# A change to a kernel

A Trainium2 kernel in Tile for eight cores. Each change is traced through the code before it is run; then its result is given, and at the end why.

## The inputs

From the reference program:

~~~python
kernel_name = 'mk_xattn_ffn_d1_seqx_r4_6728f7'
~~~

The reference program's inputs, by name, type and shape, before any split over the cores:

~~~text
x: bfloat16 [4, 1024, 256]
ctx_1024: bfloat16 [4, 64, 256]
L0_xattn_Wq: bfloat16 [256, 256]
L0_xattn_bq: bfloat16 [256]
L0_xattn_Wk: bfloat16 [256, 256]
L0_xattn_bk: bfloat16 [256]
L0_xattn_Wv: bfloat16 [256, 256]
L0_xattn_bv: bfloat16 [256]
L0_ffn_gate_w: bfloat16 [256, 8]
L0_ffn_w1: bfloat16 [8, 256, 1024]
L0_ffn_w2: bfloat16 [8, 1024, 256]
~~~

## The kernel

This version passes the check below. Lines that stand in the diff are not repeated here, as marked.

~~~python
import concourse.bass as bass
from concourse import mybir
from concourse.libnrt import PhysicalAddress, get_dma_mask_from_physical, logical_to_physical_core_id
from concourse.masks import make_identity, make_upper_triangular
BF = mybir.dt.bfloat16
F32 = mybir.dt.float32
U32 = mybir.dt.uint32
# ... lines 8 to 14 stand in the diff
    return {
        "x": (batch, "hbm", None),
        "ctx_1024": (batch, None, None),
        "L0_ffn_w1": ("hbm", None, None),
        "L0_ffn_w2": ("hbm", None, None),
    }
def phys_of(arm, rank):
    return logical_to_physical_core_id(arm.logical - arm.logical % 8 + rank, arm.node_id_4 & 1, trn_type="TRN2")
def send(cc, arm, rank, src, dst, sem):
    ph = phys_of(arm, rank)
    pa = PhysicalAddress.from_phys(ph)
    mask = get_dma_mask_from_physical(arm.pa.phys, ph)
    return bass.RemoteDMATransfer(
        dma_engine_mask=mask, src=src, dst=bass.Dst(dst, rid=pa.rid, pnc=pa.pnc, write_sem=sem.sem)
    )
def engines_between(arm, a, b):
    return bin(get_dma_mask_from_physical(phys_of(arm, a), phys_of(arm, b))).count("1")
def kernel(tc, ins, outs):
    nc = tc.nc
    V, S, G, PE = nc.vector, nc.scalar, nc.gpsimd, nc.tensor
    out = outs[0]
    with (
        tc.sbuf_pool(name="sb", bufs=1) as sb,
        tc.sbuf_pool(name="rot", bufs=2) as rot,
        tc.psum_pool(name="ps", bufs=1) as ps,
        tc.tile_pool(name="dram", bufs=1, space=bass.MemoryType.DRAM) as dram,
    ):
        def wbank(shape, dtype=F32, name="w"):
            return ps.tile(shape, dtype, name=name, tag="w", bufs=5)
        S.preload_act_table_set("natural_log_exp_and_others")
        xs = sb.tile([128, 4, 256], BF, name="xs")
        wk = sb.tile([128, 2, 256], BF, name="wk")
        wq = sb.tile([128, 2, 256], BF, name="wq")
        wv = sb.tile([128, 2, 256], BF, name="wv")
        ctx = sb.tile([64, 256], BF, name="ctx")
        gw = sb.tile([128, 2, 8], BF, name="gw")
        brow = sb.tile([1, 2, 256], BF, name="brow")
# ... lines 52 to 88 stand in the diff
        V.memset(wide[:], 1.0)
        ones = wide[:, 0:128]
        par = nc.vector.partition_id() % 2
        sel = sb.tile([128, 2], F32, name="sel")
        V.memset(sel[:, 0:1], 0.0)
        V.memset(sel[:, 1:2], 1.0)
        epst = sb.tile([128, 1], F32, name="epst")
        V.memset(epst[:], EPS)
        mean_w = sb.tile([128, 128], BF, name="mean_w")
        V.memset(mean_w[:], 1.0 / 256)
        hcol = sb.tile([128, 2], F32, name="hcol")
        V.tensor_copy(out=hcol[:, 1:2], in_=sel[:, bass.ds(par, 1)])
# ... lines 101 to 130 stand in the diff
            for k in range(2):
                PE.matmul(p[:], lhsT=wk[:, k, 128 * m : 128 * m + 128], rhs=wq[:, k], start=k == 0, stop=k == 1)
            S.copy(out=gT[:, m], in_=p[:])
        ctxT = sb.tile([128, 2, 64], BF, name="ctxT")
        p = wbank([128, 2, 64], BF, "p_ctxT")
# ... lines 136 to 148 stand in the diff
        p = wbank([128, 2], name="p_b")
        for i in range(2):
# ... lines 151 to 177 stand in the diff
            for k in range(2):
                PE.matmul(p[:, m : m + 1], lhsT=wk[:, k, 128 * m : 128 * m + 128], rhs=bq[k], start=k == 0, stop=k == 1)
        for k in range(2):
            PE.matmul(p[:, 2:10], lhsT=mean_w[:], rhs=grel[:, k], start=k == 0, stop=k == 1)
# ... lines 182 to 192 stand in the diff
        sm = sb.tile([128, 4], F32, name="sm")
        rs = sb.tile([128, 4], F32, name="rs")
        wn = sb.tile([128, 4, 64], BF, name="wn")
        a8 = sb.tile([128, 4, 8], F32, name="a8")
        for hf in range(2):
            s = wbank([128, 2, 72], name=f"sc{hf}")
            for i in range(2):
                j = 2 * hf + i
                for k in range(2):
                    PE.matmul(s[:, i], lhsT=xT[:, k, 128 * j : 128 * j + 128], rhs=mext[:, k], start=k == 0, stop=False)
                PE.matmul(s[:, i], lhsT=ones[0:1, :], rhs=rrow[:], start=False, stop=True)
# ... lines 204 to 211 stand in the diff
        p = wbank([128, 2, 8], name="p_h")
        for m in range(2):
            for k in range(2):
                PE.matmul(p[:, m], lhsT=wv[:, k, 128 * m : 128 * m + 128], rhs=mext[:, k, 64:72], start=k == 0, stop=k == 1)
        V.tensor_copy(out=wvT[:, :, 256:264], in_=p[:])
        p = wbank([128, 2], name="p_b")
        for i in range(2):
# ... lines 219 to 227 stand in the diff
            PE.matmul(p[:], lhsT=ctxT[:, k], rhs=wvT[:, k], start=k == 0, stop=False, skip_group_check=True)
# ... lines 229 to 243 stand in the diff
            p = wbank([64, 256], BF, "p_wT")
            for i in range(2):
                PE.transpose(p[:, 128 * i : 128 * i + 128], wn[:, 2 * hf + i], ident[:])
            S.copy(out=wT[:, 256 * hf : 256 * hf + 256], in_=p[:])
        for hf in range(2):
            js = slice(2 * hf, 2 * hf + 2)
            V.tensor_mul(out=a8[:, js], in0=sc[hf][:, :, 64:72], in1=std[:, js].unsqueeze(2).to_broadcast([128, 2, 8]))
        b8 = wbank([128, 4, 8], name="b8")
        for hf in range(2):
            for i in range(2):
                j = 2 * hf + i
                PE.matmul(x1[hf][:, i], lhsT=wT[:, 128 * j : 128 * j + 128], rhs=vext[:, 0:256], start=False, stop=True, skip_group_check=True)
            for i in range(2):
                j = 2 * hf + i
# ... lines 258 to 265 stand in the diff
        xo = sb.tile([128, 4, 256], BF, name="xo")
# ... lines 267 to 298 stand in the diff
        al = [sb.tile([128, 8, 256], BF, name=f"al{i}") for i in range(4)]
        shared = [pkO[:], xo[:]] + [t[:] for t in rp] + [t[:, 1:8] for t in al]
        with tc.collective(replica_groups=[list(range(8))], shared_outs=shared, sems=11) as cc:
            for arm in tc.SwitchCoreId([mybir.EngineType.Pool], n=256):
                r = arm.logical % 8
                cc.remote_dma_fused([send(cc, arm, r ^ 1, pk[:, 1], pkO[:], cc.sems[0])])
                cc.wait_inc(cc.sems[0], 16, acquire=[pkO[:]])
                cc.remote_dma_fused([send(cc, arm, r ^ 1, xm[:], xo[:], cc.sems[1])])
                cc.wait_inc(cc.sems[1], 16, acquire=[xo[:]])
            xD = dram.tile([1024, 256], BF, name="xD")
# ... lines 309 to 342 stand in the diff
            cs = sb.tile([128, ROUNDS], F32, name="cs")
            gb = sb.tile([128, ROUNDS], BF, name="gb")
            tcs = sb.tile([128, ROUNDS], F32, name="tcs")
            bmask = block[:].rearrange("p (e j) -> p e j", e=4)[:, :, 0]
            for r in range(ROUNDS):
                c = slice(r, r + 1)
                V.tensor_scalar(out=junk[:], in0=keys[0][:], scalar1=thr[:, c], scalar2=None, op0=ALU.is_ge, op1=ALU.add, accum_out=cd[:, c])
                S.activation(out=junk2[:], in_=keys[1][:], func=ACT.Sign, scale=-1.0, bias=thr[:, c], accum_out=cs[:, c])
                V.tensor_scalar(out=gb[:, c], in0=cs[:, c], scalar1=0.5, scalar2=cd[:, c], op0=ALU.mult, op1=ALU.is_le)
# ... lines 352 to 357 stand in the diff
                    V.tensor_add(out=tcs[:, c], in0=thr[:, c], in1=cst[:, c])
                    V.scalar_tensor_tensor(out=thr[:, r + 1 : r + 2], in0=jj[:, 0:1], scalar=steps[r], in1=tcs[:, c], op0=ALU.mult, op1=ALU.add)
# ... lines 360 to 385 stand in the diff
                mm(pp[:, 1], ones, rep(hs[:, 0, h], 8))
            mm(pp[:, 1, 4:8], hones[:, 0], rep(hs[:, 1, 0], 4))
            mm(pp[:, 1, 0:4], hones[:, 1], rep(hs[:, 1, 1], 4), stop=True)
            warm(ae[:, 1, 0, 0:1].to_broadcast([128, 128]), 3)
            pos = sb.tile([128, 8, 4], F32, name="pos")
            pos2 = sb.tile([128, 2, 8, 4], F32, name="pos2")
# ... lines 392 to 411 stand in the diff
            ys = [sb.tile([128, 2, 256], BF, name=f"ys{e}") for e in range(4)]
            xgs = [sb.tile([128, 2, 256], BF, name=f"xgs{e}") for e in range(4)]
            pt = [sb.tile([128, 8, 256], BF, name=f"pt{e}") for e in range(4)]
# ... lines 415 to 439 stand in the diff
                            out=xr[e][:, c], out_offset=None, in_=xD[:],
                            in_offset=bass.IndirectOffsetOnAxis(ap=rows[e][:, c : c + 1], axis=0),
                        )
                V.tensor_copy(out=tps[e][:], in_=tp[:, :, 0:1])
            def put_rows(e):
                for c in range(2):
                    G.indirect_dma_start(
                        out=zD[:], out_offset=bass.IndirectOffsetOnAxis(ap=rows[e][:, c : c + 1], axis=0),
                        in_=ys[e][:, c], in_offset=None, compute_op=ALU.add,
                    )
            def gather_transpose(e):
                p = wbank([128, 2, 256], BF, "xgT")
                for c in range(2):
                    for k in range(2):
                        PE.transpose(p[:, k, 128 * c : 128 * c + 128], xr[e][:, c, 128 * k : 128 * k + 128], ident[:])
                V.tensor_copy(out=xgs[e][:], in_=p[:])
            def ffn1(e):
                for q in range(4):
                    hp = wbank([128, 2, 256], name="hp")
                    for m in range(2):
                        hc = 2 * q + m
# ... lines 461 to 468 stand in the diff
                    V.tensor_scalar(out=ys[e][:, c], in0=yp[:], scalar1=tps[e][:, c], scalar2=None, op0=ALU.mult)
            def scatter_rows(e):
                for c in range(2):
                    V.tensor_scalar(out=sct[e - 2][:, c], in0=posr[:, e - 2], scalar1=lcol[:, c : c + 1], scalar2=None, op0=ALU.is_equal)
            obank = [None, None]
            def back(e, dst, tile_, start=False, stop=False):
                for c in range(2):
                    PE.matmul(
                        dst, lhsT=sct[e - 2][:, c, 128 * tile_ : 128 * tile_ + 128], rhs=ys[e][:, c],
                        start=start and c == 0, stop=stop and c == 1, skip_group_check=True,
                    )
# ... lines 480 to 488 stand in the diff
            slot_columns(0)
            ffn2(0)
            gather_transpose(1)
            ffn1(1)
            one_hot(3, V)
            slot_columns(3)
            put_rows(0)
            scatter_rows(2)
            scatter_rows(3)
            gather_transpose(2)
            ffn2(1)
            put_rows(1)
            for h in (1, 0):
                nc.sync.dma_start(out=z[h][:], in_=zD[512 * h : 512 * h + 512].rearrange("(j p) c -> p j c", p=128))
            ffn1(2)
            gather_transpose(3)
            ffn2(2)
            ffn1(3)
            for hf in range(2):
                obank[hf] = wbank([128, 2, 256], name=f"o{hf}")
                for i in range(2):
# ... lines 510 to 522 stand in the diff
                back(3, O(i), 4 + i, stop=True)
                S.copy(out=po[i][:], in_=O(i))
                for arm in tc.SwitchCoreId([mybir.EngineType.Pool], n=256):
                    r = arm.logical % 8
                    cc.remote_dma_fused([send(cc, arm, r ^ 1, po[i][:], rp[i][:], cc.sems[2 + i])], local_sem=cc.sems[10])
                    cc.wait_inc(cc.sems[2 + i], 16, acquire=[rp[i][:]])
            def to_first(i):
                back(3, M(i), i, stop=True)
                V.tensor_add(out=al[i][:, 0], in0=M(i), in1=rp[i][:])
                for arm in tc.SwitchCoreId([mybir.EngineType.Pool], n=256):
                    r = arm.logical % 8
                    n = sum(engines_between(arm, q, 0) for q in range(1, 8))
                    if r:
                        cc.remote_dma_fused([send(cc, arm, 0, al[i][:, 0], al[i][:, r], cc.sems[6 + i])], local_sem=cc.sems[10])
                    else:
                        cc.wait_inc(cc.sems[6 + i], n, acquire=[al[i][:, 1:8]])
            to_peer(0)
            to_peer(2)
            to_first(0)
            to_peer(1)
            to_first(2)
            to_peer(3)
            to_first(1)
            to_first(3)
            for arm in tc.SwitchCoreId([mybir.EngineType.Pool], n=256):
                r = arm.logical % 8
                n = 4 * engines_between(arm, r, r ^ 1)
                if r:
                    n += 4 * engines_between(arm, r, 0)
                cc.wait_inc(cc.sems[10], n, acquire_for_writing=[t[:] for t in po + al], block_collective=True)
            ov = out.rearrange("b s c -> (b s) c").rearrange("(r j p) c -> j p r c", r=8, p=128)
            pid_a = nc.scalar.partition_id()
            nc.scalar.dma_start(out=ov[2], in_=al[2][:], cond=pid_a < 1, cond_hint=True)
            nc.scalar.dma_start(out=ov[3], in_=al[3][:], cond=pid_a < 1, cond_hint=True)
            ordered.__exit__(None, None, None)
            pid_s = nc.sync.partition_id()
            nc.sync.dma_start(out=ov[0], in_=al[0][:], cond=pid_s < 1, cond_hint=True)
            nc.sync.dma_start(out=ov[1], in_=al[1][:], cond=pid_s < 1, cond_hint=True)
~~~

## The check

Each version is built for the chip and then run in the instruction-level simulator with its race detector on. The run must end, and the outputs must be finite and agree with the reference within bounds. A version can fail by a data race, a semaphore race, a deadlock, NaN or inf, wrong values, a read of memory that it has not written, or a refusal by the build. The simulator fills memory that was never written with NaN and refuses most reads of bytes that still belong to an earlier tile. Tile gives a tile its slot at its first write; tiles of one tag take their slots in the order in which the code first writes them, while other ready work may be reordered; a deadlock over slots is found when the kernel is built. The race detector takes semaphore waits and drains, with what follows from them, as order. Queue order serves between TensorE's matmuls and transposes, except in the row-tile case below; on another engine it does not order a compute instruction's write after an earlier compute instruction's read, whatever the distance. It also counts as data races, when nothing orders them, two engines on one PSUM bank and 32-partition quadrant, reads included; two matmuls from different row tiles of one tiling mode into one bank and quadrant; and two Pool instructions in which different Q7 cores both read or both write the same 16 partitions, the cores being counted from each operand's start partition. A wait on an engine's compute instruction covers its earlier compute instructions. Most reads of SBUF or PSUM bytes last written under another tensor's name are refused, padding included.

## Change 1, to the kernel above

~~~diff
--- before.py
+++ after.py
@@ -8,7 +8,7 @@
 ALU = mybir.AluOpType
 ACT = mybir.ActivationFunctionType
 X = mybir.AxisListType.X
-ROUNDS = 4
+ROUNDS = 3
 EPS = 1e-5
 def input_shard_spec():
     batch = ("core_a", "core_b")
@@ -52,37 +52,21 @@
         xv = ins["x"][0].rearrange("(j p) c -> p j c", p=128)
         halves = lambda name: ins[name].rearrange("(k p) d -> p k d", p=128)
         nc.sync.dma_start(out=xs[:, 0:2], in_=xv[:, 0:2])
+        nc.sync.dma_start(out=xs[:, 2:4], in_=xv[:, 2:4])
         nc.sync.dma_start(out=wk[:], in_=halves("L0_xattn_Wk"))
         nc.sync.dma_start(out=wq[:], in_=halves("L0_xattn_Wq"))
-        nc.sync.dma_start(out=xs[:, 2:4], in_=xv[:, 2:4])
         nc.sync.dma_start(out=ctx[:], in_=ins["ctx_1024"][0])
         nc.sync.dma_start(out=wv[:], in_=halves("L0_xattn_Wv"))
+        nc.sync.dma_start(out=brow[:, 1, :], in_=ins["L0_xattn_bv"][:].unsqueeze(0))
+        nc.gpsimd.dma_start(out=gw[:], in_=halves("L0_ffn_gate_w"))
         nc.gpsimd.dma_start(out=brow[:, 0, :], in_=ins["L0_xattn_bq"][:].unsqueeze(0))
-        nc.gpsimd.dma_start(out=gw[:], in_=halves("L0_ffn_gate_w"))
         ident = sb.tile([128, 128], BF, name="ident")
         make_identity(nc, ident[:])
-        nc.gpsimd.dma_start(out=brow[:, 1, :], in_=ins["L0_xattn_bv"][:].unsqueeze(0))
         w1 = [sb.tile([128, 2, 1024], BF, name=f"w1_{e}") for e in range(4)]
         w2 = [sb.tile([128, 8, 256], BF, name=f"w2_{e}") for e in range(4)]
         for e in range(4):
             nc.sync.dma_start(out=w1[e][:], in_=ins["L0_ffn_w1"][e].rearrange("(k p) h -> p k h", p=128))
             nc.sync.dma_start(out=w2[e][:], in_=ins["L0_ffn_w2"][e].rearrange("(k p) c -> p k c", p=128))
-        upper = sb.tile([128, 128], BF, name="upper")
-        make_upper_triangular(nc, upper[:], diag=False)
-        iota = sb.tile([128, 256], BF, name="iota")
-        G.iota(iota[:], [[1, 256]], base=-256, channel_multiplier=0, allow_small_or_imprecise_dtypes=True)
-        lcol = sb.tile([128, 2], F32, name="lcol")
-        G.iota(lcol[:], [[128, 2]], base=-256, channel_multiplier=1, allow_small_or_imprecise_dtypes=True)
-        off = sb.tile([128, 1], F32, name="off")
-        for g in range(4):
-            G.iota(off[32 * g : 32 * g + 32], [[0, 1]], base=0, channel_multiplier=1, allow_small_or_imprecise_dtypes=True)
-        cols = sb.tile([128, 8, 4, 3], BF, name="cols")
-        G.iota(cols[:, :, :, 1], [[128, 8], [0, 4]], base=0, channel_multiplier=0, allow_small_or_imprecise_dtypes=True)
-        G.iota(cols[:, :, :, 2], [[0, 8], [0, 4]], base=0, channel_multiplier=1, allow_small_or_imprecise_dtypes=True)
-        zero = sb.tile([128, 2048], BF, name="zero")
-        G.memset(zero[:], 0.0)
-        zD = dram.tile([1024, 256], BF, name="zD")
-        nc.sync.dma_start(out=zD[:].rearrange("(p j) c -> p (j c)", p=128), in_=zero[:])
         ordered = tc.manual_schedule(engines={mybir.EngineType.PE, mybir.EngineType.Activation, mybir.EngineType.DVE})
         ordered.__enter__()
         wide = sb.tile([128, 512], BF, name="wide")
@@ -101,30 +85,47 @@
         rrow = sb.tile([1, 72], BF, name="rrow")
         V.memset(rrow[:], 0.0)
         V.tensor_scalar(out=hcol[:, 0:1], in0=hcol[:, 1:2], scalar1=-1.0, scalar2=1.0, op0=ALU.mult, op1=ALU.add)
+        block = sb.tile([128, 128], BF, name="block")
+        lo4 = sb.tile([128, 4], F32, name="lo4")
+        hones = sb.tile([128, 2, 128], BF, name="hones")
+        steps = [32.0 ** -(r + 1) for r in range(ROUNDS)]
+        V.memset(lo4[:], -sum(steps))
+        V.memset(block[:], 0.0)
+        for g in range(4):
+            V.memset(block[32 * g : 32 * g + 32, 32 * g : 32 * g + 32], 1.0)
+        for i in range(2):
+            V.tensor_scalar(out=hones[:, i], in0=ones, scalar1=hcol[:, i : i + 1], scalar2=None, op0=ALU.mult)
         heat = ps.tile([128, 512], F32, name="heat", bufs=1)
         def warm(lhsT, n):
             for _ in range(n):
                 PE.matmul(heat[:], lhsT=lhsT, rhs=wide[:], start=True, stop=True)
-        warm(ones, 5)
+        warm(ones, 7)
         st = sb.tile([128, 4, 6], F32, name="st")
         mv = sb.tile([128, 4, 2], F32, name="mv")
         lnv = sb.tile([128, 4], F32, name="lnv")
         rstd = sb.tile([128, 4], F32, name="rstd")
         std = sb.tile([128, 4], F32, name="std")
         xn = sb.tile([128, 4, 256], BF, name="xn")
-        def stats(hf):
-            for j in (2 * hf, 2 * hf + 1):
-                V.bn_stats(out=st[:, j], in_=xs[:, j])
-            for j in (2 * hf, 2 * hf + 1):
-                V.bn_aggr(out=mv[:, j], in_=st[:, j])
+        stat = lambda j: V.bn_stats(out=st[:, j], in_=xs[:, j])
+        aggr = lambda j: V.bn_aggr(out=mv[:, j], in_=st[:, j])
         def rstds(hf):
             js = slice(2 * hf, 2 * hf + 2)
             S.activation(out=lnv[:, js], in_=mv[:, js, 1], func=ACT.Ln, bias=epst[:])
             S.activation(out=rstd[:, js], in_=lnv[:, js], func=ACT.Exp, scale=-0.5)
         def norm(j):
             V.tensor_scalar(out=xn[:, j], in0=xs[:, j], scalar1=mv[:, j, 0:1], scalar2=rstd[:, j : j + 1], op0=ALU.subtract, op1=ALU.mult)
-        stats(0)
+        stat(0)
+        stat(1)
+        stat(2)
+        aggr(0)
+        aggr(1)
+        stat(3)
         rstds(0)
+        aggr(2)
+        aggr(3)
+        norm(0)
+        norm(1)
+        rstds(1)
         gT = sb.tile([128, 2, 256], BF, name="gT")
         for m in range(2):
             p = wbank([128, 256], name="p_gT")
@@ -136,13 +137,26 @@
         for k in range(2):
             PE.transpose(p[:, k], ctx[:, 128 * k : 128 * k + 128], ident[0:64, 0:64])
         S.copy(out=ctxT[:], in_=p[:])
-        stats(1)
-        rstds(1)
+        upper = sb.tile([128, 128], BF, name="upper")
+        make_upper_triangular(nc, upper[:], diag=False)
+        iota = sb.tile([128, 256], BF, name="iota")
+        G.iota(iota[:], [[1, 256]], base=-256, channel_multiplier=0, allow_small_or_imprecise_dtypes=True)
+        lcol = sb.tile([128, 2], F32, name="lcol")
+        G.iota(lcol[:], [[128, 2]], base=-256, channel_multiplier=1, allow_small_or_imprecise_dtypes=True)
+        off = sb.tile([128, 1], F32, name="off")
+        for g in range(4):
+            G.iota(off[32 * g : 32 * g + 32], [[0, 1]], base=0, channel_multiplier=1, allow_small_or_imprecise_dtypes=True)
+        cols = sb.tile([128, 8, 4, 3], BF, name="cols")
+        G.iota(cols[:, :, :, 1], [[128, 8], [0, 4]], base=0, channel_multiplier=0, allow_small_or_imprecise_dtypes=True)
+        G.iota(cols[:, :, :, 2], [[0, 8], [0, 4]], base=0, channel_multiplier=1, allow_small_or_imprecise_dtypes=True)
+        zero = sb.tile([128, 2048], BF, name="zero")
+        G.memset(zero[:], 0.0)
+        zD = dram.tile([1024, 256], BF, name="zD")
+        nc.sync.dma_start(out=zD[:].rearrange("(p j) c -> p (j c)", p=128), in_=zero[:])
         grel = sb.tile([128, 2, 8], BF, name="grel")
         gdif = sb.tile([128, 2, 4], F32, name="gdif")
-        norm(0)
         V.tensor_sub(out=gdif[:], in0=gw[:, :, 4:8], in1=gw[:, :, 0:4])
-        norm(1)
+        norm(2)
         V.scalar_tensor_tensor(out=grel[:, :, 0:4], in0=gdif[:], scalar=hcol[:, 1:2], in1=gw[:, :, 0:4], op0=ALU.mult, op1=ALU.add)
         V.scalar_tensor_tensor(out=grel[:, :, 4:8], in0=gdif[:], scalar=hcol[:, 0:1], in1=gw[:, :, 0:4], op0=ALU.mult, op1=ALU.add)
         bcol = sb.tile([128, 4], BF, name="bcol")
@@ -151,27 +165,21 @@
             PE.matmul(p[:, i : i + 1], lhsT=brow[:, 0, 128 * i : 128 * i + 128], rhs=ones[0:1, 0:1], start=True, stop=True)
         V.tensor_copy(out=bcol[:, 0:2], in_=p[:])
         bq, bv = [[bcol[:, 2 * i + k : 2 * i + k + 1] for k in range(2)] for i in range(2)]
-        norm(2)
         norm(3)
+        xT = sb.tile([128, 2, 512], BF, name="xT")
+        def xpose(hf):
+            p = wbank([128, 2, 256], BF, "p_xT")
+            for j in (2 * hf, 2 * hf + 1):
+                for k in range(2):
+                    PE.transpose(p[:, k, 128 * (j % 2) : 128 * (j % 2) + 128], xn[:, j, 128 * k : 128 * k + 128], ident[:])
+            S.copy(out=xT[:, :, 256 * hf : 256 * hf + 256], in_=p[:])
+        xpose(0)
         mext = sb.tile([128, 2, 72], BF, name="mext")
         p = wbank([128, 2, 64], name="p_m")
         for m in range(2):
             for k in range(2):
                 PE.matmul(p[:, m], lhsT=gT[:, k, 128 * m : 128 * m + 128], rhs=ctxT[:, k], start=k == 0, stop=k == 1)
         S.copy(out=mext[:, :, 0:64], in_=p[:])
-        wvT = sb.tile([128, 2, 264], BF, name="wvT")
-        p_wvT = wbank([128, 2, 256], BF, "p_wvT")
-        for k in range(2):
-            for m in range(2):
-                PE.transpose(p_wvT[:, m, 128 * k : 128 * k + 128], wv[:, k, 128 * m : 128 * m + 128], ident[:])
-        xT = sb.tile([128, 2, 512], BF, name="xT")
-        p_xT = [wbank([128, 2, 256], BF, "p_xT") for _ in range(2)]
-        def xpose(hf):
-            for j in (2 * hf, 2 * hf + 1):
-                for k in range(2):
-                    PE.transpose(p_xT[hf][:, k, 128 * (j % 2) : 128 * (j % 2) + 128], xn[:, j, 128 * k : 128 * k + 128], ident[:])
-        xpose(0)
-        S.copy(out=xT[:, :, 0:256], in_=p_xT[0][:])
         u = sb.tile([128, 2], BF, name="u")
         p = wbank([128, 10], name="p_u")
         for m in range(2):
@@ -182,11 +190,17 @@
         V.tensor_copy(out=u[:], in_=p[:, 0:2])
         V.tensor_sub(out=mext[:, :, 64:72], in0=grel[:], in1=p[:, 2:10].unsqueeze(1).to_broadcast([128, 2, 8]))
         xpose(1)
-        V.tensor_copy(out=xT[:, :, 256:512], in_=p_xT[1][:])
         p = wbank([1, 64], name="p_r")
         for k in range(2):
             PE.matmul(p[:], lhsT=u[:, k : k + 1], rhs=ctxT[:, k], start=k == 0, stop=k == 1)
         S.copy(out=rrow[:, 0:64], in_=p[:])
+        wvT = sb.tile([128, 2, 264], BF, name="wvT")
+        p_wvT = wbank([128, 2, 256], BF, "p_wvT")
+        for k in range(2):
+            for m in range(2):
+                PE.transpose(p_wvT[:, m, 128 * k : 128 * k + 128], wv[:, k, 128 * m : 128 * m + 128], ident[:])
+        V.tensor_copy(out=wvT[:, :, 0:256], in_=p_wvT[:])
+        warm(ident[:], 2)
         sc = []
         nmx = sb.tile([128, 4], F32, name="nmx")
         ex = sb.tile([128, 4, 64], BF, name="ex")
@@ -204,8 +218,6 @@
             sc.append(s)
             js = slice(2 * hf, 2 * hf + 2)
             V.reduce_max(out=nmx[:, js], in_=s[:, :, 0:64], axis=X, negate=True)
-            if hf == 0:
-                V.tensor_copy(out=wvT[:, :, 0:256], in_=p_wvT[:])
             for i in range(2):
                 j = 2 * hf + i
                 S.activation(out=ex[:, j], in_=s[:, i, 0:64], func=ACT.Exp, bias=nmx[:, j : j + 1], accum_out=sm[:, j : j + 1])
@@ -219,9 +231,6 @@
             PE.matmul(p[:, i : i + 1], lhsT=brow[:, 1, 128 * i : 128 * i + 128], rhs=ones[0:1, 0:1], start=True, stop=True)
         V.tensor_copy(out=bcol[:, 2:4], in_=p[:])
         x1 = [ps.tile([128, 2, 256], F32, name=f"x1_{hf}", bufs=1) for hf in range(2)]
-        for hf in range(2):
-            for i in range(2):
-                PE.matmul(x1[hf][:, i], lhsT=ident[:], rhs=xs[:, 2 * hf + i], start=i == 0, stop=False, skip_group_check=True)
         vext = sb.tile([64, 264], BF, name="vext")
         p = wbank([64, 264], name="p_v")
         for k in range(2):
@@ -229,15 +238,23 @@
         PE.matmul(p[:, 0:256], lhsT=ones[0:1, 0:64], rhs=brow[:, 1], start=False, stop=False, skip_group_check=True)
         for k in range(2):
             PE.matmul(p[:, 256:264], lhsT=bv[k].to_broadcast([128, 64]), rhs=mext[:, k, 64:72], start=False, stop=k == 1, skip_group_check=True)
+        S.copy(out=vext[:], in_=p[:])
         wT = sb.tile([64, 512], BF, name="wT")
+        for hf in range(2):
+            for i in range(2):
+                PE.matmul(x1[hf][:, i], lhsT=ident[:], rhs=xs[:, 2 * hf + i], start=i == 0, stop=False, skip_group_check=True)
         def soften(hf):
             js = slice(2 * hf, 2 * hf + 2)
             V.reciprocal(out=rs[:, js], in_=sm[:, js])
             V.tensor_mul(out=wn[:, js], in0=ex[:, js], in1=rs[:, js].unsqueeze(2).to_broadcast([128, 2, 64]))
         soften(0)
-        V.tensor_copy(out=vext[:], in_=p[:])
         soften(1)
         S.activation(out=std[:], in_=lnv[:], func=ACT.Exp, scale=0.5)
+        thr = sb.tile([128, ROUNDS], F32, name="thr")
+        cst = sb.tile([128, ROUNDS], F32, name="cst")
+        V.tensor_scalar(out=thr[:, 0:1], in0=off[:], scalar1=steps[0], scalar2=None, op0=ALU.mult)
+        for r in range(ROUNDS - 1):
+            V.tensor_scalar(out=cst[:, r : r + 1], in0=off[:], scalar1=steps[r + 1] - steps[r], scalar2=-steps[r], op0=ALU.mult, op1=ALU.add)
         st1 = sb.tile([128, 4, 6], F32, name="st1")
         mv1 = sb.tile([128, 4, 2], F32, name="mv1")
         for hf in range(2):
@@ -258,8 +275,9 @@
                 PE.matmul(b8[:, j], lhsT=wT[:, 128 * j : 128 * j + 128], rhs=vext[:, 256:264], start=True, stop=True)
             for i in range(2):
                 V.bn_stats(out=st1[:, 2 * hf + i], in_=x1[hf][:, i])
-        warm(ident[:], 6)
+        warm(ident[:], 9)
         lnv1 = sb.tile([128, 4], F32, name="lnv1")
+        lns = sb.tile([128, 4], F32, name="lns")
         rstd1 = sb.tile([128, 4], F32, name="rstd1")
         nmr1 = sb.tile([128, 4], F32, name="nmr1")
         xm = sb.tile([128, 4, 256], BF, name="xm")
@@ -267,32 +285,35 @@
         lg = sb.tile([128, 4, 8], F32, name="lg")
         lg2 = sb.tile([128, 4, 8], F32, name="lg2")
         lge = sb.tile([128, 4, 8], F32, name="lge")
+        root = sb.tile([128, 4, 8], F32, name="root")
         gmx = sb.tile([128, 4], F32, name="gmx")
-        prob = sb.tile([128, 4, 8], F32, name="prob")
+        key = sb.tile([128, 4, 8], F32, name="key")
+        gsum = sb.tile([128, 4], F32, name="gsum")
+        scale = sb.tile([128, 4], F32, name="scale")
         bc = lambda t: t.unsqueeze(2).to_broadcast([128, 4, 8])
+        V.tensor_add(out=lg[:], in0=b8[:], in1=a8[:])
         for j in range(4):
             V.bn_aggr(out=mv1[:, j], in_=st1[:, j])
+        V.reduce_max(out=gmx[:], in_=lg[:], axis=X)
         S.activation(out=lnv1[:], in_=mv1[:, :, 1], func=ACT.Ln, bias=epst[:])
         S.activation(out=rstd1[:], in_=lnv1[:], func=ACT.Exp, scale=-0.5)
-        V.tensor_add(out=lg[:], in0=b8[:], in1=a8[:])
-        V.reduce_max(out=gmx[:], in_=lg[:], axis=X)
         V.tensor_sub(out=lg2[:], in0=lg[:], in1=bc(gmx[:]))
         V.tensor_mul(out=lg[:], in0=lg2[:], in1=bc(rstd1[:]))
+        V.scalar_tensor_tensor(out=nmr1[:], in0=mv1[:, :, 0], scalar=-1.0, in1=rstd1[:], op0=ALU.mult, op1=ALU.mult)
         S.activation(out=lge[:], in_=lg[:], func=ACT.Exp)
-        V.scalar_tensor_tensor(out=nmr1[:], in0=mv1[:, :, 0], scalar=-1.0, in1=rstd1[:], op0=ALU.mult, op1=ALU.mult)
-        gsum = sb.tile([128, 4], F32, name="gsum")
+        S.activation(out=root[:], in_=lg[:], func=ACT.Exp, scale=0.25)
         V.reduce_sum(out=gsum[:], in_=lge[:], axis=X)
-        V.reciprocal(out=gmx[:], in_=gsum[:])
+        S.activation(out=lns[:], in_=gsum[:], func=ACT.Ln)
+        S.activation(out=scale[:], in_=lns[:], func=ACT.Exp, scale=-0.25)
         pk = sb.tile([128, 2, 2, 4, 4], BF, name="pk")
         pkO = sb.tile([128, 2, 4, 4], BF, name="pkO")
-        rb = gmx[:].unsqueeze(2).to_broadcast([128, 4, 4])
+        rb = scale[:].unsqueeze(2).to_broadcast([128, 4, 4])
+        V.tensor_mul(out=pk[:, 1, 0], in0=root[:, :, 4:8], in1=rb)
+        V.tensor_mul(out=key[:], in0=root[:], in1=bc(scale[:]))
+        V.tensor_mul(out=pk[:, 0, 0], in0=root[:, :, 0:4], in1=rb)
         for i in (1, 0):
-            es = slice(4 * i, 4 * i + 4)
-            V.tensor_mul(out=pk[:, i, 0], in0=lge[:, :, es], in1=rb)
-            V.tensor_mul(out=prob[:, :, es], in0=lge[:, :, es], in1=rb)
-        for i in (1, 0):
-            V.tensor_sub(out=pk[:, i, 1], in0=prob[:, :, 4 * i : 4 * i + 4], in1=pk[:, i, 0])
-        for j in range(4):
+            V.tensor_sub(out=pk[:, i, 1], in0=key[:, :, 4 * i : 4 * i + 4], in1=pk[:, i, 0])
+        for j in range(3):
             S.activation(out=xm[:, j], in_=x1[j // 2][:, j % 2], func=ACT.Identity, bias=nmr1[:, j : j + 1], scale=rstd1[:, j : j + 1])
         po = [sb.tile([128, 256], BF, name=f"po{i}") for i in range(4)]
         rp = [sb.tile([128, 256], BF, name=f"rp{i}") for i in range(4)]
@@ -309,34 +330,27 @@
             xDv = xD[:].rearrange("(j p) c -> p j c", p=128)
             nc.sync.dma_start(out=xDv[:, 0:4], in_=xm[:])
             nc.sync.dma_start(out=xDv[:, 4:8], in_=xo[:])
-            block = sb.tile([128, 128], BF, name="block")
-            steps = [32.0 ** -(r + 1) for r in range(ROUNDS)]
-            thr = sb.tile([128, ROUNDS], F32, name="thr")
-            cst = sb.tile([128, ROUNDS], F32, name="cst")
-            lo4 = sb.tile([128, 4], F32, name="lo4")
-            hones = sb.tile([128, 2, 128], BF, name="hones")
-            V.memset(lo4[:], -sum(steps))
-            V.memset(block[:], 0.0)
-            for g in range(4):
-                V.memset(block[32 * g : 32 * g + 32, 32 * g : 32 * g + 32], 1.0)
-            for i in range(2):
-                V.tensor_scalar(out=hones[:, i], in0=ones, scalar1=hcol[:, i : i + 1], scalar2=None, op0=ALU.mult)
-            V.tensor_scalar(out=thr[:, 0:1], in0=off[:], scalar1=steps[0], scalar2=None, op0=ALU.mult)
-            for r in range(ROUNDS - 1):
-                V.tensor_scalar(out=cst[:, r : r + 1], in0=off[:], scalar1=steps[r + 1] - steps[r], scalar2=-steps[r], op0=ALU.mult, op1=ALU.add)
             pks = [pk[:, 0], pkO[:]]
             ptile = lambda s, j: pks[j // 4][:, s, j % 4]
             pb = [[sb.tile([128, 4, 128], BF, name=f"pb{h}{s}") for s in range(2)] for h in range(2)]
             kt = sb.tile([128, 8, 4], F32, name="kt")
+            kt2 = sb.tile([128, 8, 4], F32, name="kt2")
+            kq = sb.tile([128, 2, 8, 4], F32, name="kq")
+            bc8 = lambda t: t.unsqueeze(1).to_broadcast([128, 8, 4])
             keys = [wbank([128, 512], name=f"keys{h}") for h in range(2)]
             for h in range(2):
                 for s in range(2):
-                    V.tensor_copy(
+                    (S.copy if h and s else V.tensor_copy)(
                         out=pb[h][s][:].rearrange("p j (e q) -> p j e q", e=4),
                         in_=pks[h][:, s].unsqueeze(3).to_broadcast([128, 4, 4, 32]),
                     )
+                if h == 0:
+                    V.tensor_scalar(out=xm[:, 3], in0=x1[1][:, 1], scalar1=rstd1[:, 3:4], scalar2=nmr1[:, 3:4], op0=ALU.mult, op1=ALU.add)
+                for s in range(2):
                     for j in range(4):
                         PE.matmul(keys[h][:, 128 * j : 128 * j + 128], lhsT=pb[h][s][:, j], rhs=ident[:], start=s == 0 and j == 0, stop=s == 1, skip_group_check=True)
+                if h == 0:
+                    warm(ident[:], 4)
             junk = sb.tile([128, 512], BF, name="junk")
             junk2 = sb.tile([128, 512], BF, name="junk2")
             cd = sb.tile([128, ROUNDS], F32, name="cd")
@@ -352,6 +366,11 @@
                 if r == 0:
                     for h in range(2):
                         V.tensor_add(out=kt[:, 4 * h : 4 * h + 4], in0=pks[h][:, 0], in1=pks[h][:, 1])
+                if r + 1 == ROUNDS:
+                    S.preload_act_table_set("gelu_and_others")
+                    V.tensor_sub(out=kt2[:], in0=kt[:], in1=bc8(lo4[:]))
+                    V.tensor_scalar(out=kq[:, 1], in0=kt2[:], scalar1=1.0 / steps[-1], scalar2=None, op0=ALU.mult)
+                    V.tensor_scalar(out=kq[:, 0], in0=kt2[:], scalar1=1.0 / steps[-1], scalar2=-1.0, op0=ALU.mult, op1=ALU.add)
                 jj = wbank([128, 5], name="jj")
                 if r + 1 < ROUNDS:
                     PE.matmul(jj[:, 0:1], lhsT=block[:], rhs=gb[:, c], start=True, stop=True)
@@ -360,26 +379,24 @@
                 jl = wbank([128, 4], name="jl")
                 PE.matmul(jl[:], lhsT=gb[:, c].to_broadcast([128, 128]), rhs=bmask, start=True, stop=True)
                 warm(gb[:, c].to_broadcast([128, 128]), 3)
-                V.scalar_tensor_tensor(out=lo4[:], in0=jl[:], scalar=steps[r], in1=lo4[:], op0=ALU.mult, op1=ALU.add)
-            hi4 = sb.tile([128, 4], F32, name="hi4")
-            V.tensor_scalar(out=hi4[:], in0=lo4[:], scalar1=steps[-1], scalar2=None, op0=ALU.add)
+                if r + 1 < ROUNDS:
+                    V.scalar_tensor_tensor(out=lo4[:], in0=jl[:], scalar=steps[r], in1=lo4[:], op0=ALU.mult, op1=ALU.add)
             ae = sb.tile([128, 2, 8, 4], BF, name="ae")
             ge = sb.tile([128, 8, 4], BF, name="ge")
-            bc8 = lambda t: t.unsqueeze(1).to_broadcast([128, 8, 4])
-            V.tensor_tensor(out=ae[:, 0], in0=kt[:], in1=bc8(hi4[:]), op=ALU.is_gt)
-            V.tensor_tensor(out=ge[:], in0=kt[:], in1=bc8(lo4[:]), op=ALU.is_ge)
-            V.tensor_sub(out=ae[:, 1], in0=ge[:], in1=ae[:, 0])
+            V.tensor_tensor(out=ae[:, 0], in0=kq[:, 0], in1=bc8(jl[:]), op=ALU.is_gt)
+            V.tensor_tensor(out=ge[:], in0=kq[:, 1], in1=bc8(jl[:]), op=ALU.is_ge)
             hs = sb.tile([128, 2, 2, 4], BF, name="hs")
             with nc.allow_low_precision(reason="counts of at most four"):
                 for a in range(2):
                     V.reduce_sum(out=hs[:, a], in_=ae[:, a].rearrange("p (h j) e -> p h e j", h=2), axis=X)
+                    if a == 0:
+                        V.tensor_sub(out=ae[:, 1], in0=ge[:], in1=ae[:, 0])
             pp = wbank([128, 2, 8, 4], name="pp")
             mm = lambda o, l, r_, start=False, stop=False: PE.matmul(o, lhsT=l, rhs=r_, start=start, stop=stop, skip_group_check=True)
             mm(pp[:], upper[:], ae[:], start=True)
             for h in range(2):
                 for i in range(3):
-                    for a in range(2):
-                        mm(pp[:, a, 4 * h + i + 1 : 4 * h + 4], ones, ae[:, a, 4 * h + i : 4 * h + i + 1].to_broadcast([128, 3 - i, 4]))
+                    mm(pp[:, :, 4 * h + i + 1 : 4 * h + 4], ones, ae[:, :, 4 * h + i : 4 * h + i + 1].to_broadcast([128, 2, 3 - i, 4]))
             rep = lambda t, n: t.unsqueeze(1).to_broadcast([128, n, 4])
             mm(pp[:, 0, 4:8], ones, rep(hs[:, 0, 0], 4))
             for h in range(2):
@@ -392,20 +409,6 @@
             posb = sb.tile([128, 4, 8], BF, name="posb")
             V.scalar_tensor_tensor(out=pos2[:], in0=pp[:], scalar=-256.0, in1=ae[:], op0=ALU.add, op1=ALU.mult)
             V.tensor_add(out=pos[:], in0=pos2[:, 0], in1=pos2[:, 1])
-            V.tensor_copy(out=posb[:], in_=pos[:].rearrange("p j e -> p e j"))
-            p = wbank([32, 128], BF, "p_pos")
-            PE.transpose(p[:], posb[:].rearrange("p e j -> p (e j)"), ident[:])
-            posT = sb.tile([32, 128], BF, name="posT")
-            S.copy(out=posT[:], in_=p[:])
-            posD = dram.tile([32, 128], BF, name="posD")
-            posr = sb.tile([128, 2, 1024], BF, name="posr")
-            nc.sync.dma_start(out=posD[:], in_=posT[:])
-            nc.sync.dma_start(out=posr[:], in_=posD[16:32].rearrange("(o a) b -> o (a b)", o=1).to_broadcast([128, 2048]))
-            ordered.__exit__(None, None, None)
-            ordered = tc.manual_schedule(engines={mybir.EngineType.PE})
-            ordered.__enter__()
-            for h in range(2):
-                V.tensor_copy(out=cols[:, 4 * h : 4 * h + 4, :, 0], in_=pks[h][:, 0])
             sct = [sb.tile([128, 2, 1024], BF, name=f"sct{e}") for e in range(2)]
             rows = [sb.tile([128, 2], U32, name=f"rows{e}") for e in range(4)]
             z = [sb.tile([128, 4, 256], BF, name=f"z{h}") for h in range(2)]
@@ -415,25 +418,23 @@
             xr = [sb.tile([128, 2, 256], BF, name=f"xr{e}") for e in range(4)]
             hT = [sb.tile([128, 8, 256], BF, name=f"hT{e}") for e in range(4)]
             tps = [sb.tile([128, 2, 1], F32, name=f"tps{e}") for e in range(4)]
-            def one_hot(e, eng):
-                for j in range(8):
+            def one_hot(e, eng, tiles=range(8)):
+                for j in tiles:
                     eng.tensor_scalar(out=pt[e][:, j], in0=iota[:], scalar1=pos[:, j, e : e + 1], scalar2=None, op0=ALU.is_equal)
-            def gather_matmul(e):
+            def gather_matmul(e, tiles):
                 xg = [wbank([128, 256], name="xg") for _ in range(2)]
-                for j in range(8):
+                for j in tiles:
                     for k in range(2):
                         src = (xm if j < 4 else xo)[:, j % 4, 128 * k : 128 * k + 128]
                         PE.matmul(xg[k][:], lhsT=src, rhs=pt[e][:, j], start=j == 0, stop=j == 7)
-                for k in range(2):
-                    (S.copy if k else V.tensor_copy)(out=xgs[e][:, k], in_=xg[k][:])
+                return xg
             def slot_columns(e):
                 tp = wbank([128, 2, 3], name="tp")
                 for c in range(2):
                     for j in range(8):
                         PE.matmul(tp[:, c], lhsT=pt[e][:, j, 128 * c : 128 * c + 128], rhs=cols[:, j, e], start=j == 0, stop=j == 7)
-                tmp = rot.tile([128, 2], F32, name="tmp")
-                V.tensor_copy(out=tmp[:], in_=tp[:, :, 1])
-                V.tensor_add(out=rows[e][:], in0=tmp[:], in1=tp[:, :, 2])
+                with nc.allow_low_precision(reason="row numbers below 1024"):
+                    V.reduce_sum(out=rows[e][:], in_=tp[:, :, 1:3], axis=X)
                 if e:
                     for c in range(2):
                         G.indirect_dma_start(
@@ -461,8 +462,13 @@
                         for k in range(2):
                             PE.matmul(hp[:, m], lhsT=w1[e][:, k, 128 * hc : 128 * hc + 128], rhs=xgs[e][:, k], start=k == 0, stop=k == 1)
                     S.activation(out=hT[e][:, 2 * q : 2 * q + 2], in_=hp[:], func=ACT.Gelu)
-            def ffn2(e):
+            def O_rest():
+                for i in (0, 2, 1, 3):
+                    PE.matmul(O(i), lhsT=ident[:], rhs=z[1][:, i], start=False, stop=False, skip_group_check=True)
+            def ffn2(e, between=None):
                 for c in range(2):
+                    if c and between:
+                        between()
                     yp = wbank([128, 256], name="yp")
                     for hc in range(8):
                         PE.matmul(yp[:], lhsT=hT[e][:, hc, 128 * c : 128 * c + 128], rhs=w2[e][:, hc], start=hc == 0, stop=hc == 7)
@@ -480,9 +486,26 @@
             O = lambda i: obank[i // 2][:, i % 2]
             M = lambda i: x1[i // 2][:, i % 2]
             one_hot(0, V)
-            one_hot(1, V)
-            gather_matmul(0)
+            V.tensor_copy(out=posb[:], in_=pos[:].rearrange("p j e -> p e j"))
+            xg = gather_matmul(0, range(8))
+            p = wbank([32, 128], BF, "p_pos")
+            PE.transpose(p[:], posb[:].rearrange("p e j -> p (e j)"), ident[:])
+            posT = sb.tile([32, 128], BF, name="posT")
+            posD = dram.tile([32, 128], BF, name="posD")
+            posr = sb.tile([128, 2, 1024], BF, name="posr")
+            one_hot(1, V, range(4))
+            V.tensor_copy(out=xgs[0][:, 0], in_=xg[0][:])
+            S.copy(out=xgs[0][:, 1], in_=xg[1][:])
+            one_hot(1, V, range(4, 8))
+            S.copy(out=posT[:], in_=p[:])
+            nc.sync.dma_start(out=posD[:], in_=posT[:])
+            nc.sync.dma_start(out=posr[:], in_=posD[16:32].rearrange("(o a) b -> o (a b)", o=1).to_broadcast([128, 2048]))
+            V.tensor_mul(out=kt2[:], in0=kt[:], in1=kt[:])
+            V.tensor_mul(out=cols[:, :, :, 0], in0=kt2[:], in1=kt2[:])
             slot_columns(1)
+            ordered.__exit__(None, None, None)
+            ordered = tc.manual_schedule(engines={mybir.EngineType.PE})
+            ordered.__enter__()
             ffn1(0)
             one_hot(2, V)
             slot_columns(2)
@@ -510,13 +533,11 @@
                     back(2, obank[hf][:, i], 4 + 2 * hf + i, start=i == 0)
             for i in range(4):
                 back(2, M(i), i)
-            ffn2(3)
+            ffn2(3, O_rest)
             ordered.__exit__(None, None, None)
             ordered = tc.manual_schedule(engines={mybir.EngineType.PE, mybir.EngineType.Activation, mybir.EngineType.DVE})
             ordered.__enter__()
             order = (0, 2, 1, 3)
-            for i in order:
-                PE.matmul(O(i), lhsT=ident[:], rhs=z[1][:, i], start=False, stop=False, skip_group_check=True)
             for i in order:
                 PE.matmul(M(i), lhsT=ident[:], rhs=z[0][:, i], start=False, stop=False, skip_group_check=True)
             def to_peer(i):
~~~

### Trace

1. The diff, in order.
 - `ROUNDS` goes from 4 to 3, so `thr`, `cst`, `cd`, `cs`, `gb` and `tcs` get 3 columns.
 - The input DMAs are reordered; the Pool iotas, `zero`, `zD` and `upper` move later.
 - `block`, `lo4`, `hones` and `steps` move to the front; `stats` splits into `stat` and `aggr`.
 - `xpose` takes its own "w" bank per call, and `p_wvT` moves after `p_r`.
 - The `vext` copy moves to ScalarE, the identity matmuls into `x1` move later, and `thr`/`cst` move earlier.
 - Keys become fourth roots (`root`, `lns`, `scale`, `key`). `xm` is written by ScalarE for `range(3)` only, and `xm[:, 3]` is written by `V.tensor_scalar` in the `pb` loop.
 - `kt2` and `kq` replace `hi4`, a table preload is added, and `pp` matmuls merge over `a`.
 - `posb`, `posT` and `posr` move after `one_hot(0, V)`; `cols[..., 0]` becomes `kt` to the fourth power.
 - `slot_columns` uses `reduce_sum`; the z[1] matmuls move into `ffn2(3, O_rest)`.

2. Front. `lo4` and `block` need `steps` and `ones`; `wide` and `hcol` are written above them. `thr` reads `off`, whose four iotas now stand before it in the text. `stat(2)` reads `xs[:, 2]`, loaded by the second DMA. `rstds(1)` follows `aggr(2)` and `aggr(3)`, and `norm(2)` and `norm(3)` follow `rstds(1)`. Each name has its writer ahead of its reader.

3. Can the "w" tag (5 slots) deadlock under the fixed order? PSUM holds 5 + `heat` + two `x1` = 8 banks, as before. The sequence is p_gT, p_gT, p_ctxT, p_b, p_xT, p_m, p_u, p_xT, p_r, p_wvT, sc0, sc1, p_h, p_b, p_v. Each is evacuated right after its matmuls, except sc0 and sc1, which live until the `a8` multiplies. At p_wT0 the holders may be sc0, sc1 and p_v plus two freed slots. The `a8` multiplies wait only on `std` and `sc`, not on p_wT, so no cycle forms. In the rounds, keys0, keys1, jj and jl take four slots; the last jl stays for `ae` and `ge`, and pp takes another. xg0, xg1 and p_pos follow with pp, keys and jl already read. This closes.

4. Is `vext` on ScalarE legal? `p` is [64, 264] fp32, 1056 bytes, inside one 2 KiB bank, and the output is bf16 in SBUF. The Trainium skill's PSUM page lets ScalarE read PSUM. The copy precedes the `x1` and `b8` matmuls that read `vext`. It is legal.

5. Does the three-round search still pick 256 rows? Steps are 2^-5, 2^-10 and 2^-15. `thr` in round r+1 is (jj − 1)·steps[r] added to the running base, plus off·steps[r+1], exact in fp32. At r = 2 `lo4` holds −s0 − s1 − s2 + jl0·s0 + jl1·s1. `kq[:, 1]` is (kt − lo4)/s2, so `kq[:, 1] >= jl` is the old kt ≥ lo4 + jl·s2; `kq[:, 0]` subtracts 1 for the old `hi4` test. The fourth root is monotone, so the order of rows is kept. The bin is 2^-15 in the root, about 3e-5 in probability near 0.15, which is below the bf16 noise of the scores. `cols` takes kt^4, the probability again. No fault found.

6. `preload_act_table_set("gelu_and_others")` stands after the last Sign activation. What follows on ScalarE is copies and Gelu. The skill's activation page names that set and says a load is placed before any activation that needs one. This closes.

7. The merged `pp` matmul has output [128, 2, 3−i, 4] and rhs `ae[:, :, 4h+i : 4h+i+1]` broadcast to the same shape. For h = 0, i = 0 the columns are 1..3 in both `a`; for i = 2 only column 3. `ae[:, 1]` is written before it. Equal to the old pairs.

8. Who writes `xm[:, 3]` before its first read? Trace order is as follows. `for j in range(3): S.activation(out=xm[:, j], ...)` covers j = 0, 1 and 2. Then comes the collective: `cc.remote_dma_fused([send(cc, arm, r ^ 1, xm[:], xo[:], cc.sems[1])])` reads all of `xm`, [128, 4, 256], column block 3 included (bytes 1536 to 2047 of each partition's 2048). Then `nc.sync.dma_start(out=xDv[:, 0:4], in_=xm[:])` reads all four blocks again. Only afterwards, in the `pb` loop at h == 0, stands `V.tensor_scalar(out=xm[:, 3], in0=x1[1][:, 1], ...)`.

9. Can scheduling put the VectorE write before the send? Dependencies follow the order in which the code records accesses. At the send, the recorded writers of `xm` are three activations. The later `tensor_scalar` therefore gets a write-after-read dependency on the send and the xD DMA, and has to wait for them. The reordering goes the wrong way: the write is forced after the read, not before it. So the missing order is not a race but a settled read of bytes nobody has written.

10. Could a left-out line write block 3 earlier? The hunk shows `for j in range(3)` in full, then `po` and `rp`; the next printed lines are `al`, `shared` and the collective. No space remains for another write. `xm` has one name and one slot, and no loop re-enters it.

11. The remaining places, briefly. `kt2` is reused for kt² after `kq` has read it. `reduce_sum` into U32 rows sums two values under `allow_low_precision`. `O_rest` runs between the two halves of `ffn2(3)`, and `z[1]` is loaded earlier. Nothing there comes ahead of step 8.

12. Forecast: the fault in steps 8 to 10 is certain on every schedule. The send to the peer and the copy to `xD` read a quarter of `xm` before anything wrote it. The bytes are NaN-filled, so NaN would follow into `xo` and the gathers, but the unwritten read is met first.

Verdict before the run: it reads memory that it has not written, or goes out of bounds (chance of passing: 4 in 100).

### Result

The version read memory that it had not written, or went out of bounds.

~~~text
concourse.bass_interp.WorkerFailure: Worker process crashed during simulation: 1 (exit code 1), 2 (exit code 1), 3 (exit code 1), 4 (exit code 1), 5 (exit code 1), 6 (exit code 1), 7 (exit code 1), 8 (exit code 1)
Worker 1 raised RuntimeError: Attempt to read data for sbuf tensor xm_389 (id: 68) accessed memory that's partially uninitialized
(The other workers' errors are in this exception's `raised`, and on stderr.)
~~~

## Trying a fix

Step 8 found it: `xm_389` in the message is `xm`, whose block 3 is unwritten at the send. A repair must record `xm[:, 3]` before the send; moving the VectorE line ahead of the collective keeps the three-to-one split over the engines.

~~~diff
--- before.py
+++ after.py
@@ -316,4 +316,5 @@
         for j in range(3):
             S.activation(out=xm[:, j], in_=x1[j // 2][:, j % 2], func=ACT.Identity, bias=nmr1[:, j : j + 1], scale=rstd1[:, j : j + 1])
+        V.tensor_scalar(out=xm[:, 3], in0=x1[1][:, 1], scalar1=rstd1[:, 3:4], scalar2=nmr1[:, 3:4], op0=ALU.mult, op1=ALU.add)
         po = [sb.tile([128, 256], BF, name=f"po{i}") for i in range(4)]
         rp = [sb.tile([128, 256], BF, name=f"rp{i}") for i in range(4)]
@@ -345,6 +346,4 @@
                         in_=pks[h][:, s].unsqueeze(3).to_broadcast([128, 4, 4, 32]),
                     )
-                if h == 0:
-                    V.tensor_scalar(out=xm[:, 3], in0=x1[1][:, 1], scalar1=rstd1[:, 3:4], scalar2=nmr1[:, 3:4], op0=ALU.mult, op1=ALU.add)
                 for s in range(2):
                     for j in range(4):
~~~

All four blocks of `xm` now have a recorded writer before the send and the copy to `xDv`, so both wait for it. `rstd1`, `nmr1` and `x1[1]` are already written there. The moved line shares the `x1[1]` bank with the activation for j = 2, and Tile orders that pair. No tile or bank is added. What remains is a hidden fault in the new search, the U32 `reduce_sum` or the slot order. Chance of passing: 86 in 100.

The patched version passed the check.

The run confirms that recording the write of `xm[:, 3]` before the collective closes the fault; the patched version was not run on a chip. The patch cures it: the send now waits for the one write that it lacked, as it waited for that block's write before the change. It gives up the late place of the write: on VectorE it now precedes the h = 0 `pb` copies, and the bank order of `x1[1]` puts it behind the j = 2 activation. Writing it ahead of the `range(3)` loop would likely mend it too.

## Why change 1 failed

Tile takes dependencies in the order in which the code records accesses, so a write recorded after a read of the same bytes is held behind that read and cannot supply them. The message bears this out: at a read, part of `xm` was still unwritten. Before the change, `for j in range(4)` wrote every block of `xm` ahead of both reads.

A chip would be harmed too: by the code, the peer's `xo` and this core's `xD` receive stale bytes for 128 of the 512 local rows, and the gathers read them. Not run on a chip.

The trace in hindsight. Steps 8 to 10 decided it, and they hold. Checked against the code, one step has a slip without weight: step 2 says that `lo4` and `block` need `steps` and `ones`, but `block` is written by plain memsets and needs neither; it is `hones` that reads `ones` and `hcol`. Step 12 names both reads without saying which is met first, and the message names only the tensor, so that stays open. Step 5's "below the bf16 noise of the scores" rested on an estimate. The patched version's pass settles for this check the doubts of steps 3, 5, 6 and 7, whose lines stand unchanged in it; step 4's `vext` copy passed too. The trace named no second fault.

To carry over. When a change moves the write of one slice of a tile to a later place in the code, on whichever engine, find every read that covers the slice (whole-tile sends and DMAs included) and check that the new write is recorded before the first of them.
